# A change to a kernel

A Trainium2 kernel in raw Bass for eight cores. Each change is traced through the code before it is run; then its result is given, and at the end why.

## The inputs

The reference program's inputs, by name, type and shape, before any split over the cores:

~~~text
x: float32 [16, 56, 56, 384]
L0_conv_w_h: float32 [384, 384]
L0_conv_b_h: float32 [384]
L0_conv_w_c: float32 [384, 384]
L0_conv_b_c: float32 [384]
L0_conv_w_r1: float32 [384, 96]
L0_conv_b_r1: float32 [96]
L0_conv_w_r2: float32 [96, 1152]
L0_conv_b_r2: float32 [1152]
L0_conv_w_p: float32 [384, 384]
L0_conv_b_p: float32 [384]
~~~

## The kernel

This version passes the check below. Parts that the changes do not touch are left out, as marked.

~~~python
import numpy as np
import concourse.bass as bass
from concourse import mybir
from contextlib import ExitStack
WINDOW_W, WINDOW_C = 5, 20
LOW, HIGH = WINDOW_C // 2, WINDOW_C - WINDOW_C // 2 - 1
SHIFT_PERIOD = 8
SHIFTS = (-2, -1, 0, 1, 2, 1, 0, -1)
MOVED = tuple(r for r in range(SHIFT_PERIOD) if SHIFTS[r])
STILL = tuple(r for r in range(SHIFT_PERIOD) if not SHIFTS[r])
GROUPS = 32
EPS = 1e-5
TINY = 2.0 ** -63
P = 128
CORES = 8
ERF_TOP = (-2.72614225801306e-10, 2.77068142495902e-08, -2.10102402082508e-06, -5.69250639462346e-05,
           -7.34990630326855e-04, -2.95459980854025e-03, -1.60960333262415e-02)
ERF_LOW = (0.0, 0.0, -1.45660718464996e-05, -2.13374055278905e-04, -1.68282697438203e-03,
           -7.37332916720468e-03, -1.42647390514189e-02)
def geometry(shape):
    B, H, W, C = shape
    g = dict(B=B, H=H, W=W, C=C, KT=C // P, NPX=H * W, ROWS=8)
    g["PITCH"] = W + 2
    g["CHUNKS"] = H // g["ROWS"]
    g["CPX"] = g["ROWS"] * W
    return g
def edge_rows(C):
    KT, rows, at = C // P, [], 0
    for k in range(KT - 1):
        rows.append((k, P - LOW, LOW, at))
        at += LOW
    for k in range(1, KT):
        rows.append((k, 0, HIGH, at))
        at += HIGH
    return rows, at
def channel_slabs(C):
    KT, each = C // P, P // SHIFT_PERIOD
    def block(t, r):
        return [t * P + q * SHIFT_PERIOD + r for q in range(each)]
    last = [block(KT - 1, r) for r in MOVED]
    more = SHIFT_PERIOD - len(MOVED)
    slabs = [sum([block(t, r) for r in MOVED] + last[more * t:more * (t + 1)], []) for t in range(KT - 1)]
    rest = sum(last[more * (KT - 1):], [])
    return slabs, rest, [c for c in range(C) if c % SHIFT_PERIOD in STILL]
def constant_blob(g):
    C, KT, W, H = g["C"], g["KT"], g["W"], g["H"]
    blobs, at = ([], []), {}
    def put(name, a, blob=0):
        full = np.zeros((P, a.shape[1]), np.float32)
        full[:a.shape[0]] = a
        n = sum(b.shape[1] for b in blobs[blob])
        blobs[blob].append(full)
        at[name] = (n, n + a.shape[1])
    c = np.arange(C)
    per = C // GROUPS
    same = (c[:, None] // per == c[None, :] // per).astype(np.float64)
# ... lines 57 to 69 left out
    for m in range(KT):
        edge = np.zeros((P, P))
        for k, first, count, row in rows:
            if abs(k - m) == 1:
                part = box[k * P + first:k * P + first + count, m * P:(m + 1) * P]
                edge[row:row + count] = part
                edge[P // 2 + row:P // 2 + row + count] = part
        put(f"edge{m}", edge, 1)
    w = np.r_[0:WINDOW_W // 2, W - WINDOW_W // 2:W]
# ... lines 79 to 92 left out
class Steps:
    def __init__(self, eng, sem, per_image, image):
        self.eng, self.sem, self.per, self.base, self.k = eng, sem, per_image, per_image * image, 0
    def __call__(self, ins):
        self.k += 1
        ins.then_inc(self.sem, 1)
    def settle(self):
        self.eng.wait_ge(self.sem, self.base + self.k)
    def then(self, ins):
        self(ins)
        self.settle()
    def end(self):
        assert self.k == self.per, (self.k, self.per)
def build(nc, g, at, xP, whT, whsT, wcT, w_p, w_r1, w_r2, vecs, blob, ones, outP):
    f32, f16, bf16 = mybir.dt.float32, mybir.dt.float16, mybir.dt.bfloat16
    ALU, ACT, AX = mybir.AluOpType, mybir.ActivationFunctionType, mybir.AxisListType
    B, H, W, C, KT, NPX = (g[k] for k in ("B", "H", "W", "C", "KT", "NPX"))
    ROWS, CHUNKS, CPX, PITCH = (g[k] for k in ("ROWS", "CHUNKS", "CPX", "PITCH"))
    assert B == 2
    CQ = w_r1.shape[1]
    BANK = 512
    HALO = 2 * W
    SLAB = ROWS * PITCH
    LEAD = WINDOW_W
    ROW = LEAD + SLAB
    WS = 64.0
    GM = KT * CHUNKS
    NF = 2 * KT
    SLOT = (0, 1, 2, 0, 1, 2, 1)
    SLOTS = 3
    USES = [SLOT.count(s) for s in range(SLOTS)]
    slabs, rest, still = channel_slabs(C)
    FULL, REST = len(slabs), len(rest)
    REST_K = 3 * REST
    NH = FULL * P + REST_K
    EACH = P // SHIFT_PERIOD
    STILL_AT, STILL_STEP = STILL[0], STILL[1] - STILL[0]
    XG0, XG1, XH, XA = 14, 14, 12, 10
    READS = ((0, 1, 2, 3, 4, 5, 6), (6, 5, 4, 0, 1, 2, 3))
    STAGED = (4, 5, 6)
    EDGES, EDGE_N = edge_rows(C)
    LOWROW = P // 2
    EDGE_K = LOWROW + EDGE_N
# ... lines 136 to 138 left out
    with ctx:
        def sb(name, shape, dt=f32):
            return ctx.enter_context(nc.sbuf_tensor(name, shape, dt))
        def sem(name):
            return ctx.enter_context(nc.semaphore(name))
# ... lines 144 to 147 left out
        def part_of_arena(name):
            a = 0
            for other, n in parts.items():
                if other == name:
                    return arena[:, a:a + n]
                a += n
# ... lines 154 to 169 left out
        gated_c = gated[:, 2 * KT * NH:2 * KT * (NH + C)].rearrange("p (t k n) -> p t k n", t=KT, k=2)
        hl = sb("hl", [P, KT, 2, NPX + 2 * HALO], f16)
        sh = sb("sh", [P, SLOTS, 2 * FULL + 1, CPX + 2], f16)
        x1 = sb("x1", [P, CHUNKS, KT, ROW])
        x1_flat = x1[:, :, :, :].rearrange("p c t n -> p (c t n)")
# ... lines 175 to 179 left out
        def ratio_rows(flat):
            return flat.rearrange("p (t n) -> p t n", t=KT)
# ... lines 182 to 186 left out
        image1_sums += [ratio_rows(stg_flat[:, 0:KT * SLAB])]
        image1_sums += [hl[:, :, part, 0:2 * SLAB].bitcast(f32) for part in range(2)]
        low = [ratio_rows(a.bitcast(bf16)) for a in (
            arena[:, 4 * KT * SLAB:4 * KT * SLAB + KT * SLAB // 2],
# ... lines 191 to 216 left out
        hx = sb("hx", [P, 2, KT])
        padv = sb("padv", [P, 2 * KT, 2], f16)
        hp = sb("hp", [CQ, 8])
        ef = sb("ef", [CQ, 2])
# ... lines 221 to 234 left out
        ps_md = ctx.enter_context(nc.psum_tensor("ps_md", [P, 4, BANK], f32))
        ps_nums = ctx.enter_context(nc.psum_tensor("ps_nums", [P, KT, BANK], f32))
# ... lines 237 to 240 left out
        ps_p = ctx.enter_context(nc.psum_tensor("ps_p", [P, BANK], f32))
        fold_ps = [*ps_num, *ps_den]
        spare_edge = sh[:, :, :, :].rearrange("p s k n -> p (s k n)")
        E_N = 2 * SLAB
        second = ratio_rows(spare_edge[:, 4 * E_N:4 * E_N + 2 * KT * ROW].bitcast(f32))
        def squares(done):
            return second if done >= CHUNKS and (done - CHUNKS) % 2 == 0 else xq
        def squares_last(done):
            return max((d + 1 for d in range(done) if squares(d) is squares(done)), default=0)
        buffers = [(sums[:, b, :, :, :], edge[:, b, :, :]) for b in range(2)]
        for b in range(2):
            a, e = (b + 1) * 2 * SLAB, b * 2 * E_N
            buffers.append((hl[:, :, :, a:a + 2 * SLAB].bitcast(f32).rearrange("p t q n -> p q t n"),
                            spare_edge[:, e:e + 2 * E_N].bitcast(f32).rearrange("p (q n) -> p q n", q=2)))
        def buffer(done):
            return buffers[done % 2 if done < CHUNKS else (2, 3, 1, 0)[(done - CHUNKS) % 4]]
        def window_sums(done):
            return buffer(done)[0][:, 0, :, :] if done < CHUNKS else image1_sums[done - CHUNKS]
        def last_use(done):
            return max((d for d in range(done) if buffer(d)[0] is buffer(done)[0]), default=None)
        def lent(t, start, n, parts=P):
            return x1_flat[0:parts, t * NPX + start:t * NPX + start + n]
        def by_tile(a):
            return a.rearrange("p (t n) -> p t n", t=KT)
        wh_in, wp_in = (by_tile(lent(n, 0, KT * C)) for n in range(2))
        wr1 = by_tile(lent(0, 2 * KT * C, KT * CQ))
        def k(name, parts=P):
            a, b = at[name]
            return cst[0:parts, a:b]
        def k16(name):
            a, b = at[name]
            return one16[:, a:b]
# ... lines 273 to 275 left out
        a_ps = ps_p[:, 48:48 + 3 * KT].rearrange("p (m s) -> p m s", s=3)
        b_ps = ps_p[:, 72:72 + 2 * KT].rearrange("p (m k) -> p m k", k=2)
        hc_ps = ps_num[2][0:CQ, 0:1]
        stat1_ps = ps_p[:, 96:96 + 6 * KT].rearrange("p (m s) -> p m s", s=6)
        def rows_of(a, lead):
            return a[:, lead:lead + SLAB].rearrange("p (r w) -> p r w", w=PITCH)[:, :, 0:W]
        def high(a):
            return a.bitcast(bf16).rearrange("p (n h) -> p n h", h=2)[:, :, 1]
        def windows(a):
            return a.rearrange("p (r w) -> p r w", w=PITCH)[:, :, WINDOW_W // 2:WINDOW_W // 2 + W]
        def shifted(eng, slot, times):
            eng.wait_ge(s_sh[slot], 16 * len(MOVES) * times)
            eng.wait_ge(s_shr[slot], 16 * len(REST_MOVES) * times)
        def folded(c):
            return (REST_K if c == FULL else P), (KT + c if c < KT else c - KT)
        def staged(img, d):
            return img > 0 and d in STAGED
        def x_chunk(img, d, part):
            if staged(img, d):
                return stg[:, STAGED.index(d), :, part, :]
            return hl[:, :, part, HALO + d * CPX:HALO + (d + 1) * CPX]
        def x_loaded(img, c):
            return xin[:, c % 2, :, :] if img else first_x[c]
        def x1_rows(kt, c):
            return rows_of(x1[:, c, kt, :], LEAD)
        def ratio_tile(done, n):
            return rows_of(ratio(done)[:, n, :], LEAD)
        def ratio_all(done):
            return ratio(done)[:, :, LEAD:ROW].rearrange("p t (r w) -> p t r w", w=PITCH)[:, :, :, 0:W]
        def all_pixels(banks):
            return banks[:, :, 0:CPX].rearrange("p t (r w) -> p t r w", w=W)
        def pixels(bank):
            return bank.rearrange("p (r w) -> p r w", w=W)
        def ratio(done):
            return ratios[done % len(ratios)]
        s_const = sem("small_const_loaded")
        s_big = sem("ident_and_band_loaded")
        s_edge = sem("edge_matrices_loaded")
        s_w = sem("branch_weights_loaded")
        s_wc = sem("w_c_loaded")
        s_ws = sem("w_h_in_slab_order_loaded")
        s_w2 = sem("w_r2_loaded")
        s_wp = sem("w_p_loaded")
        s_vec = sem("biases_loaded")
        s_one = sem("zeros_and_ones_loaded")
        s_zero = sem("zeros_written")
        s_sR = sem("setup_products")
        s_rw = sem("mean_path_weights_written")
        s_sRc = sem("setup_products_copied")
        s_whi = sem("weights_high_written")
        s_wlo = sem("weights_low_written")
        s_x0 = [sem(f"first_x_loaded{c}") for c in range(CHUNKS)]
        s_x = [sem(f"x_loaded{s}") for s in range(2)]
        s_pl = sem("first_x_low_written")
        s_late = sem("last_of_first_x_low_written")
        s_hi = sem("x_high_written")
        s_pf = sem("x_low_and_stats_written")
        s_sh = [sem(f"shifted_loaded{s}") for s in range(SLOTS)]
        s_shr = [sem(f"shifted_rest_loaded{s}") for s in range(SLOTS)]
        s_pad = sem("pads_written")
        s_c0 = sem("x_stat_steps")
        s_c1 = sem("x1_stat_steps")
        s_ch = sem("gelu_steps")
        s_ca = sem("softmax_steps")
        s_erf = sem("erf_steps")
        s_bs = sem("bias_steps")
        s_m0 = sem("x_moments")
        s_m1 = sem("x1_moments")
        s_g0 = sem("x_group_moments")
        s_g1 = sem("x1_group_moments")
        s_v0 = sem("x_variance")
        s_v1 = sem("x1_variance")
        s_padv = sem("mean_in_parts")
        s_l0 = sem("x_log")
        s_l1 = sem("x1_log")
        s_r0 = sem("x_rstd_first")
        s_r1 = sem("x1_rstd_first")
        s_hx = sem("means_ready")
        s_h = sem("hidden_product")
        s_gel = sem("gelu_ready")
        s_a = sem("logits")
        s_am = sem("logits_less_max")
        s_ae = sem("exponentials")
        s_g = sem("gates_ready")
        s_gh = sem("gated_high_written")
        s_gl = sem("gated_low_written")
        s_gc = sem("w_c_gated")
        s_gz = sem("still_channels_added")
        s_b = sem("bias_product")
        s_br = sem("bias_ready")
        s_f = sem("fold_product")
        s_fd = sem("fold_diagonal")
        s_fh = sem("fold_high")
        s_fl = sem("fold_low")
        s_mm = sem("projected")
        s_yb = sem("mean_taken_off")
        s_me = sem("x1_written")
        s_st1 = sem("x1_stats_written")
        s_stc = sem("staged_copied")
        s_x1z = sem("x1_pads_cleared")
        s_rz = sem("ratio_pads_cleared")
        s_s = [sem(f"sums_written{b}") for b in range(B)]
        s_fix = sem("cut_sums_completed")
        s_q = sem("squares_written")
        s_qw = sem("square_sums_written")
        s_tap = sem("cut_windows_scaled")
        s_sq = sem("sums_squared")
        s_lo = sem("num_sums_low_written")
        s_e = [sem(f"edges_copied{b}") for b in range(2)]
        s_ep = [sem(f"edges_copied_by_pool{b}") for b in range(2)]
        s_el = sem("edges_low_written")
        s_den = sem("den_ready")
        s_num = sem("num_ready")
        s_ln = sem("log_written")
        s_rec = sem("reciprocal_written")
        s_rat = sem("ratio_written")
        s_st = [sem(f"x1_stored{c}") for c in range(CHUNKS)]
        s_acc = [sem(f"ratio_added{b}") for b in range(len(ratios))]
        s_out = sem("last_out_written")
        s_last = sem("last_out_stored")
        def wait(eng, s, value):
            if value > 0:
                eng.wait_ge(s, value)
        ROUND_READ = ("read:0 read:1 read:2 read:3 read:4 read:5 read:6 moments0 lost norm0 pads hidden gate bias",)
        ROUND_FOLD = ("fold:0 late:5 fold:1 late:6 fold:2 fold:3 fold:4 fold:5",)
        ROUND_FIRST = (
# ... lines 402 to 405 left out
            "project:4.0 keep:4.0 read:6 project:4.1 keep:4.1 moments0 lost project:4.2 keep:4.2",
            "project:5.0 keep:5.0 norm0 project:5.1 keep:5.1 project:5.2 keep:5.2 pads hidden",
            "project:6.0 keep:6.0 gate shift:2 project:6.1 keep:6.1 bias project:6.2 keep:6.2",
        )
        ROUND_BOTH = (
# ... lines 411 to 413 left out
        ) + tuple(
            f"tile:{c}.0 tile:{c}.1 tile:{c}.2 window:{c + 2} square:{c + 2} quotient:{c}.0 quotient:{c}.1 quotient:{c}.2 "
            f"project:{c + 2}.0 keep:{c + 2}.0 fix:{c + 2} ssq:{c + 2} project:{c + 2}.1 energy:{c + 2} keep:{c + 2}.1 "
            f"edges:{c + 2} project:{c + 2}.2 keep:{c + 2}.2 "
            + (f"low:{c + 2} window:{c + 2}@2 edge:{c + 2}" if c < CHUNKS - 3 else "") for c in range(CHUNKS - 2))
        LEFT = CHUNKS - 2
        END = CHUNKS - 1
        ROUND_LAST = (
# ... lines 422 to 427 left out
        BY_CHUNK = ("low", "square", "window", "fix", "ssq", "energy", "edges", "edge", "tile", "quotient", "dens", "nums", "logs", "ratio")
        def items(words, i):
            for word in " ".join(words).split():
                word, _, img = word.partition("@")
                what, _, at_ = word.partition(":")
                c, _, n = at_.partition(".")
                c, n = int(c or 0), int(n or 0)
                if what not in BY_CHUNK or c < CHUNKS:
                    yield (what, c, n), int(img or i)
        def rounds(do):
            for words, i in ((ROUND_READ, -1), (ROUND_FOLD, 0), (ROUND_FIRST, 0), (ROUND_BOTH, 1), (ROUND_LAST, 2)):
                for it, img in items(words, i):
                    do(it, img)
        BY_POOL = (0, 1, 2, 4)
        LATE = (5, 6)
        LAST_SLAB = [name for name in at if name.startswith("slab")][-1]
        block = ctx.enter_context(nc.Block())
        def shift(eng, i, c, moves, ready):
            same = [d for d in range(CHUNKS) if SLOT[d] == SLOT[c]]
            prev = [d for d in same if d < c]
            if prev:
                eng.wait_ge(s_mm, GM * i + KT * (prev[-1] + 1))
            elif i:
                eng.wait_ge(s_mm, GM * (i - 1) + KT * (same[-1] + 1))
            for place, row, parts, tiles, src_parts in moves:
                a = HALO + c * CPX - SHIFTS[place] * W
                eng.dma_start(sh[row:row + EACH, SLOT[c], parts, 2:2 + CPX],
                              hl[place:P:SHIFT_PERIOD, tiles, src_parts, a:a + CPX]).then_inc(ready[SLOT[c]], 16)
        MOVES, REST_MOVES = [], []
        for j, place in enumerate(MOVED):
            MOVES.append((place, j * EACH, slice(0, 2 * FULL), slice(0, FULL), slice(0, 2)))
            slab, more = divmod(j, SHIFT_PERIOD - len(MOVED))
            if slab < FULL:
                MOVES.append((place, (len(MOVED) + more) * EACH, slice(2 * slab, 2 * slab + 2), FULL, slice(0, 2)))
            else:
                for copy, part in enumerate((0, 0, 1)):
                    REST_MOVES.append((place, copy * REST + more * EACH, 2 * FULL, FULL, part))
        def shifts(eng, what, c, n, i, moves, ready):
            if what == "moments0" and i < 0:
                eng.wait_ge(s_pf, CHUNKS)
                eng.wait_ge(s_pl, len(BY_POOL))
                shift(eng, 0, 1, moves, ready)
            elif what == "pads":
                eng.wait_ge(s_pad, i + 2)
                shift(eng, i + 1, 0, moves, ready)
                if i < 0:
# ... lines 474 to 484 left out
        def copy_edges(eng, i, c, rows, copied):
            done = CHUNKS * (i - 1) + c
            if i == B:
                eng.wait_ge(s_zero, 3 + 1 + 2)
            wait(eng, s_el, done - 1)
            eng.wait_ge(s_sq, done + 1)
            eng.wait_ge(s_tap, done + 1)
            for kt, first, count, row in rows:
                eng.dma_start(buffer(done)[1][row:row + count, :, :],
                              buffer(done)[0][first:first + count, :, kt, :]).then_inc(copied[done % 2], 16)
        @block.sync
        def _(sp):
            def load_x(c):
                sp.dma_start(first_x[c], x_v[0, READS[0][c]]).then_inc(s_x0[c], 16)
            def load_w(dst, src, ready):
                sp.dma_start(dst, src.rearrange("(t p) n -> p t n", p=P)).then_inc(ready, 16)
            def load_ones(first, last, ready):
                a, b = at[first][0], at[last][1]
                sp.dma_start(one16[:, a:b].bitcast(f32), ones[:, a // 2:b // 2]).then_inc(ready, 16)
# ... lines 504 to 520 left out
            def do(it, i):
# ... lines 522 to 530 left out
                elif what == "staged":
                    sp.wait_ge(s_mm, GM * i)
                    for m, d in enumerate(STAGED):
                        a = HALO + d * CPX
                        sp.dma_start(hl[:, :, :, a:a + CPX], stg[:, m, :, :, :]).then_inc(s_stc, 16)
                elif what == "edges":
                    copy_edges(sp, i, c, EDGES if i < B else EDGES[0::2], s_e)
                elif what == "ratio" and c == CHUNKS - 1:
                    for kt in range(KT):
                        sp.wait_ge(s_out, kt + 1)
                        sp.dma_start(out_v[i - 1, c][:, kt, :],
                                     ratio(CHUNKS * (i - 1) + c)[:, kt, :]).then_inc(s_last, 16)
                elif what == "keep" and n == KT - 1 and (i, c) != (B - 1, CHUNKS - 1):
                    sp.wait_ge(s_me, GM * i + KT * (c + 1))
                    sp.wait_ge(s_x1z, 2)
                    sp.dma_start(out_v[i, c], x1[:, c, :, :]).then_inc(s_st[c], 16)
                shifts(sp, what, c, n, i, MOVES, s_sh)
            rounds(do)
            for c in range(CHUNKS):
                sp.wait_ge(s_st[c], 16 * (B if c < CHUNKS - 1 else B - 1))
            for b in range(len(ratios)):
                sp.wait_ge(s_acc[b], 16 * len(range(b, CHUNKS * B - 1, len(ratios))))
            sp.wait_ge(s_last, 16 * KT)
        @block.gpsimd
        def _(pool):
            def clear_pads(a, done):
                nc.gpsimd.memset(a[:, :, 0:LEAD], 0.0).then_inc(done, 1)
                nc.gpsimd.memset(a[:, :, LEAD:ROW].rearrange("p m (r w) -> p m r w", w=PITCH)[:, :, :, W:PITCH],
                                 0.0).then_inc(done, 1)
            nc.gpsimd.memset(tinyc[:, :], TINY).then_inc(s_zero, 1)
            nc.gpsimd.memset(xq[:, :, :], 0.0).then_inc(s_zero, 1)
            nc.gpsimd.memset(edge[:, :, :, :], 0.0).then_inc(s_zero, 1)
            def do(it, i):
                what, c, n = it
                if what == "moments1" and i == B:
                    pool.wait_ge(s_mm, GM * B)
                    for free in [second, *(ed for _, ed in buffers[2:])]:
                        nc.gpsimd.memset(free, 0.0).then_inc(s_zero, 1)
                elif what == "clear":
                    pool.wait_ge(s_mm, GM)
                    pool.wait_ge(s_f, NF * B)
                    pool.wait_ge(s_stc, 16 * len(STAGED))
                    for r in ratios:
                        clear_pads(r, s_rz)
                elif what == "quotient" and n == KT - 1:
                    done = CHUNKS * (i - 1) + c
                    pool.wait_ge(s_rat, KT * (done + 1))
                    pool.wait_ge(s_st[c], 16 * i)
                    pool.dma_start(out_v[i - 1, c], ratio(done), accum_op=ALU.add).then_inc(s_acc[done % len(ratios)], 16)
                elif what == "edges" and i == B:
                    copy_edges(pool, i, c, EDGES[1::2], s_ep)
                elif what == "ratio" and c < CHUNKS - 1:
                    done = CHUNKS * (i - 1) + c
                    pool.wait_ge(s_st[c], 16 * i)
                    pool.wait_ge(s_rat, GM + KT * (c + 1))
                    pool.dma_start(out_v[i - 1, c], ratio(done), accum_op=ALU.add).then_inc(s_acc[done % len(ratios)], 16)
                elif what == "read" and i < 0:
                    if c in BY_POOL:
                        pool.wait_ge(s_hi, c + 1)
                        nc.gpsimd.tensor_tensor(x_chunk(0, READS[0][c], 1), first_x[c], x_chunk(0, READS[0][c], 0),
                                                ALU.subtract).then_inc(s_pl, 1)
                elif what == "gate" and i < 0:
                    pool.wait_ge(s_sR, 3)
                    pool.wait_ge(s_wlo, 1)
                    clear_pads(x1[:, :, :, :].rearrange("p c t n -> p (c t) n"), s_x1z)
                shifts(pool, what, c, n, i, REST_MOVES, s_shr)
            rounds(do)
        def rstd_start(act, s_v, s_l, s_r, var, lnv, rs, i):
            act.wait_ge(s_v, i + 1)
            nc.scalar.activation(lnv[:, :], var[:, :], ACT.Ln).then_inc(s_l, 1)
            act.wait_ge(s_l, i + 1)
            nc.scalar.activation(rs[:, :], lnv[:, :], ACT.Exp, scale=-0.5).then_inc(s_r, 1)
        @block.scalar
        def _(act):
            nc.scalar.preload_act_table_set("natural_log_exp_and_others")
            def branch(s, dst, f):
                act.wait_ge(s_sR, 1 + 2 * s)
                nc.scalar.activation(dst[:, :, :], by_tile(ps_num[s][:, 0:KT * CQ]), ACT.Copy,
                                     scale=f).then_inc(s_rw, 1)
            def do(it, i):
                what, c, n = it
                if what == "norm0":
                    img = i + 1
                    rstd_start(act, s_v0, s_l0, s_r0, var0, lnv0, rs0, img)
                elif what == "pads":
                    img = i + 1
                    act.wait_ge(s_padv, img + 1)
                    if img:
                        act.wait_ge(s_mm, GM * i + KT)
                        for s in range(SLOTS):
                            shifted(act, s, USES[s] * img)
                    for a in (0, HALO + NPX):
                        nc.scalar.copy(hl[:, :, :, a:a + HALO],
                                       padv[:, 0:KT, :].unsqueeze(3).to_broadcast([P, KT, 2, HALO]))
                    nc.scalar.copy(sh[:, 0, 0:2 * FULL, 1:2],
                                   padv[:, KT:KT + FULL, :].rearrange("p t k -> p (t k)").unsqueeze(2))
                    for a, b, part in ((0, 2 * REST, 0), (2 * REST, REST_K, 1)):
                        ins = nc.scalar.copy(sh[a:b, 0, 2 * FULL, 1:2], padv[a:b, KT + FULL, part:part + 1])
                    ins.then_inc(s_pad, 1)
                    if img == 0:
                        branch(1, r_c, 1.0)
                        act.wait_ge(s_wp, 16)
                        nc.scalar.activation(wp16[:, :, 0, :], wp_in, ACT.Copy, scale=WS).then_inc(s_whi, 1)
                elif what == "norm1":
                    rstd_start(act, s_v1, s_l1, s_r1, var1, lnv1, rs1, i - 1)
                elif what == "gate":
                    act.wait_ge(s_am, i + 2)
                    nc.scalar.activation(al[:, :, :], al[:, :, :], ACT.Exp).then_inc(s_ae, 1)
                    act.wait_ge(s_g, i + 2)
                    act.wait_ge(s_pf, CHUNKS * (i + 2))
                    act.wait_ge(s_pl, len(BY_POOL))
                    act.wait_ge(s_ws, 16)
                    act.wait_ge(s_wc, 16)
                    for kt in range(KT):
                        nc.scalar.activation(gated_h[:, kt, 0, :], wh[:, kt, 0:NH], ACT.Copy,
                                             scale=gA[:, kt:kt + 1]).then_inc(s_gh, 1)
                    for kt in range(KT):
                        nc.scalar.activation(wcg[:, kt, :], wc[:, kt, :], ACT.Copy,
                                             scale=gB[:, kt:kt + 1]).then_inc(s_gc, 1)
                    for kt in range(KT):
                        act.wait_ge(s_gz, KT * (i + 1) + kt + 1)
                        nc.scalar.copy(gated_c[:, kt, 0, :], wcg[:, kt, :]).then_inc(s_gh, 1)
                elif what == "fold":
                    if c < KT:
                        act.wait_ge(s_f, NF * i + c + 1)
                    else:
                        act.wait_ge(s_fd, KT * i + c - KT + 1)
                    n, q = folded(c)
                    nc.scalar.activation(w16[0:n, i, c, 0, :], fold_ps[c % len(fold_ps)][0:n, 0:C], ACT.Copy,
                                         scale=rsw[0:n, q:q + 1]).then_inc(s_fh, 1)
                elif what == "read":
                    img, d = i + 1, READS[i + 1][c]
                    if img:
                        act.wait_ge(s_x[c % 2], 16 * (c // 2 + 1))
                    else:
                        act.wait_ge(s_x0[c], 16)
                    if img and c == 0:
                        act.wait_ge(s_pl, len(BY_POOL))
                        act.wait_ge(s_late, len(LATE))
                        act.wait_ge(s_pf, CHUNKS)
                    if img and not staged(img, d):
                        act.wait_ge(s_mm, GM * i + KT * (d + 1))
                        for e in ((0, 1) if d == 0 else (d + 1,)):
                            nth = sum(1 for f in range(e) if SLOT[f] == SLOT[e])
                            shifted(act, SLOT[e], (USES[SLOT[e]] * i + nth + 1))
                    nc.scalar.copy(x_chunk(img, d, 0), x_loaded(img, c)).then_inc(s_hi, 1)
                    if i < 0 and c == CHUNKS - 1:
                        branch(0, r_h, 2.0)
                elif what == "keep":
                    m = KT * c + n
                    act.wait_ge(s_mm, GM * i + m + 1)
                    if c == 0:
                        act.wait_ge(s_br, i + 1)
                        nc.scalar.activation(yb[:, n:n + 1], ps_m[m % 2][:, 0:1], ACT.Identity, bias=bsum[:, n:n + 1],
                                             scale=-1.0 / WS).then_inc(s_yb, 1)
                        act.wait_ge(s_yb, KT * i + n + 1)
                    if n == 0 and i:
                        act.wait_ge(s_st[c], 16)
                    if i:
                        act.wait_ge(s_s[0], KT * c + n + 1)
                        act.wait_ge(s_q, KT * c + n + 1)
                    a = 1 if c == 0 else 0
                    nc.scalar.activation(x1_rows(n, c), pixels(ps_m[m % 2][:, a:a + CPX]), ACT.Identity,
                                         bias=yb[:, n:n + 1], scale=1.0 / WS,
                                         accum_out=st1[:, n, 0, c:c + 1]).then_inc(s_me, 1)
                    act.wait_ge(s_me, GM * i + m + 1)
                    nc.scalar.activation(pixels(squared[:, :]), x1_rows(n, c), ACT.Square,
                                         accum_out=st1[:, n, 1, c:c + 1]).then_inc(s_st1, 1)
# ... lines 699 to 707 left out
                elif what == "ssq":
                    done = CHUNKS * (i - 1) + c
                    act.wait_ge(s_fix, done + 1)
                    if i == B:
                        act.wait_ge(s_mm, GM * B)
                        if last_use(done) is not None:
                            act.wait_ge(s_num, KT * (last_use(done) + 1))
                    for kt in range(KT):
                        ins = nc.scalar.activation(buffer(done)[0][:, 0, kt, :], window_sums(done)[:, kt, :], ACT.Square,
                                                   bias=nb5[:, kt:kt + 1], scale=rs1[:, kt:kt + 1])
                    ins.then_inc(s_sq, 1)
                elif what == "tile":
                    done = CHUNKS * (i - 1) + c
# ... lines 721 to 731 left out
                elif what == "logs":
                    done = CHUNKS * (i - 1) + c
                    act.wait_ge(s_acc[done % len(ratios)], 16 * (done // len(ratios)))
                    if c == CHUNKS - 1:
                        for n in range(KT):
                            r = ratio_tile(done, n)
                            act.wait_ge(s_den, KT * done + n + 1)
                            nc.scalar.activation(r, pixels(ps_dens[:, n, 0:CPX]), ACT.Ln, bias=tinyc[:, :],
                                                 scale=float(WINDOW_W)).then_inc(s_ln, 1)
                            act.wait_ge(s_ln, GM + c + n + 1)
                            nc.scalar.activation(r, r, ACT.Exp, scale=-1.0).then_inc(s_rec, 1)
                        return
                    act.wait_ge(s_den, KT * (done + 1))
                    r = ratio_all(done)
                    nc.scalar.activation(r, all_pixels(ps_dens), ACT.Ln, bias=tinyc[:, :],
                                         scale=float(WINDOW_W)).then_inc(s_ln, 1)
                    act.wait_ge(s_ln, GM + c + 1)
                    nc.scalar.activation(r, r, ACT.Exp, scale=-1.0).then_inc(s_rec, 1)
            act.wait_ge(s_zero, 3)
            rounds(do)
        def newton(step, var, rs, tmp):
            step.then(nc.vector.tensor_tensor(tmp[:, :], rs[:, :], rs[:, :], ALU.mult))
            step.then(nc.vector.scalar_tensor_tensor(tmp[:, :], var[:, :], -0.5, tmp[:, :], ALU.mult, ALU.mult))
            step.then(nc.vector.scalar_tensor_tensor(rs[:, :], tmp[:, :], 1.5, rs[:, :], ALU.add, ALU.mult))
        @block.vector
        def _(dve):
            chains = {}
            def bias_sum():
                dve.wait_ge(s_vec, 16)
                nc.vector.tensor_scalar(bias2[:, :], cols[:, 0, :], 2.0, None, ALU.mult).then_inc(s_sRc, 1)
                dve.wait_ge(s_sRc, 1)
                nc.vector.tensor_tensor(bias2[:, :], bias2[:, :], cols[:, 1, :], ALU.add).then_inc(s_sRc, 1)
            def setup():
                dve.wait_ge(s_sR, 2)
                nc.vector.tensor_tensor(hconst[:, :], hc_ps, br1[:, :], ALU.add).then_inc(s_sRc, 1)
                dve.wait_ge(s_sRc, 3)
            def in_parts(step, mp):
                halves = high(mp[:, :, :, :].rearrange("p t k s -> p (t k s)")).rearrange(
                    "p (t k s) -> p t k s", k=3, s=2)
                step.then(nc.vector.tensor_tensor(mp[:, :, 1, :], mp[:, :, 0, :], halves[:, :, 0, :], ALU.subtract))
                return nc.vector.tensor_tensor(mp[:, :, 2, :], mp[:, :, 1, :], halves[:, :, 1, :], ALU.subtract)
            def joined(step, gs, ps, share):
                step.then(nc.vector.tensor_reduce(gs[:, :, :], ps.rearrange("p m (k s) -> p m s k", s=2), AX.X,
                                                  ALU.add))
                step.then(nc.vector.tensor_scalar(gs[:, :, :], gs[:, :, :], share, None, ALU.mult))
            def moments(step, st, mp, tmp):
                for kt in range(KT):
                    ins = nc.vector.bn_aggr(mp[:, kt, 0, :], st[:, kt, :, :].rearrange("p c s -> p (c s)"))
                step.then(ins)
                step.then(nc.vector.tensor_tensor(tmp[:, 0:KT], mp[:, :, 0, 0], mp[:, :, 0, 0], ALU.mult))
                step.then(nc.vector.tensor_tensor(mp[:, :, 0, 1], mp[:, :, 0, 1], tmp[:, 0:KT], ALU.add))
            def do(it, i):
                what, c, n = it
                if what == "read":
                    img, d, m = i + 1, READS[i + 1][c], CHUNKS * (i + 1) + c
                    src = x_loaded(img, c)
                    if m == CHUNKS - 1:
                        bias_sum()
                    dve.wait_ge(*((s_x[c % 2], 16 * (c // 2 + 1)) if img else (s_x0[c], 16)))
                    for kt in range(KT):
                        ins = nc.vector.bn_stats(st0[:, kt, d, :], src[:, kt, :])
                    if d in (0, CHUNKS - 1):
                        e, a = (0, 0) if d == 0 else (2, CPX - 2 * W)
                        ins = nc.vector.tensor_reduce(rows[:, :, e:e + 2], src[:, :, a:a + 2 * W].rearrange(
                            "p t (r w) -> p t r w", w=W), AX.X, ALU.add)
                    if img or c not in BY_POOL + LATE:
                        dve.wait_ge(s_hi, m + 1)
                        ins = nc.vector.tensor_tensor(x_chunk(img, d, 1), src, x_chunk(img, d, 0), ALU.subtract)
                    ins.then_inc(s_pf, 1)
                elif what == "lost":
                    img = i + 1
# ... lines 803 to 805 left out
                    step.then(nc.vector.tensor_tensor(
                        rows[:, :, :], rows[:, :, :], k("lost").unsqueeze(1).to_broadcast([P, KT, 4]), ALU.mult))
                    step.then(nc.vector.tensor_reduce(lost[:, :], rows[:, :, :], AX.X, ALU.add))
                elif what == "moments0":
# ... lines 810 to 815 left out
                elif what == "norm0":
# ... lines 817 to 823 left out
                    nc.vector.tensor_scalar(var0[:, :], var0[:, :], 0.0, EPS, ALU.max, ALU.add).then_inc(s_v0, 1)
                    step(nc.vector.tensor_copy(padv[:, :, 0], gs0[:, :, 0]))
                    step.then(nc.vector.tensor_tensor(hx[:, 1, :], mp0[:, :, 0, 0], gs0[:, 0:KT, 0], ALU.subtract))
                    nc.vector.tensor_tensor(padv[:, :, 1], gs0[:, :, 0], padv[:, :, 0], ALU.subtract).then_inc(s_padv, 1)
                    step.then(nc.vector.tensor_tensor(hx[:, 0, :], hx[:, 1, :], lost[:, :], ALU.subtract))
                    step.then(nc.vector.scalar_tensor_tensor(hx[:, 0, :], gs0[:, 0:KT, 0], k("lost_share"),
# ... lines 830 to 833 left out
                    for s in range(2):
                        ins = nc.vector.tensor_tensor(hx[:, s, :], hx[:, s, :], rs0[:, 0:KT], ALU.mult)
                    ins.then_inc(s_hx, 1)
                    step2(nc.vector.scalar_tensor_tensor(sd0[:, :], var0[:, 0:KT], WS * WS, rs0[:, 0:KT], ALU.mult,
                                                         ALU.mult))
# ... lines 839 to 874 left out
                elif what == "gate":
# ... lines 876 to 878 left out
                    step.then(nc.vector.tensor_reduce(mx[:, :], al[:, :, :], AX.X, ALU.max))
                    nc.vector.tensor_tensor(al[:, :, :], al[:, :, :], mx[:, :].unsqueeze(2).to_broadcast([P, KT, 3]),
                                            ALU.subtract).then_inc(s_am, 1)
                    dve.wait_ge(s_ae, i + 2)
# ... lines 883 to 917 left out
                elif what == "fold":
# ... lines 919 to 927 left out
                    n, q = folded(c)
                    a, b, part = (REST, 2 * REST, 0) if c == FULL else (0, n, 1)
                    nc.vector.scalar_tensor_tensor(w16[a:b, i, c, part, :], m[a:b, 0:C], rsw[a:b, q:q + 1],
                                                   w16[a:b, i, c, 0, :], ALU.mult, ALU.subtract).then_inc(s_fl, 1)
                elif what == "moments1":
                    j = i - 1
                    step = Steps(dve, s_c1, XG1, j)
                    dve.wait_ge(s_st1, GM * (j + 1))
                    step.then(nc.vector.tensor_reduce(mp1[:, :, 0, :], st1[:, :, :, :], AX.X, ALU.add))
                    step.then(nc.vector.tensor_scalar(mp1[:, :, 0, :], mp1[:, :, 0, :], 1.0 / NPX, None, ALU.mult))
                    in_parts(step, mp1).then_inc(s_m1, 1)
                    chains["x1"] = step
                elif what == "norm1":
# ... lines 941 to 951 left out
                    step(nc.vector.tensor_scalar(nb1[:, :], nb1[:, :], -1.0, None, ALU.mult))
                    step(nc.vector.tensor_tensor(cut5[:, :, :], gs1[:, :, 0].unsqueeze(2).to_broadcast([P, KT, 4]),
                                                 k("missed").unsqueeze(1).to_broadcast([P, KT, 4]), ALU.mult))
                    step.settle()
                    step.end()
                elif what == "window":
# ... lines 958 to 967 left out
                    for kt in range(KT):
                        dve.wait_ge(s_me, GM * (i - 1) + KT * c + kt + 1)
                        nc.vector.tensor_tensor_scan(window_sums(done)[:, kt, :], x1[:, c, kt, LEAD:ROW],
                                                     x1[:, c, kt, 0:SLAB], 0.0, ALU.add,
                                                     ALU.subtract).then_inc(s_s[i - 1], 1)
                elif what == "fix":
# ... lines 974 to 976 left out
                    for side in range(2):
                        a = WINDOW_W // 2 + side * (W - 2)
                        ins = nc.vector.tensor_tensor(
                            short[:, :, :, a:a + 2], short[:, :, :, a:a + 2],
                            cut5[:, :, 2 * side:2 * side + 2].unsqueeze(2).to_broadcast([P, KT, ROWS, 2]), ALU.add)
                    ins.then_inc(s_fix, 1)
                elif what == "energy":
                    done = CHUNKS * (i - 1) + c
                    if i == B:
                        dve.wait_ge(s_mm, GM * B)
                        if last_use(done) is not None:
                            dve.wait_ge(s_num, KT * (last_use(done) + 1))
# ... lines 989 to 995 left out
                    for side in range(2):
                        a = WINDOW_W // 2 + side * (W - 2)
                        ins = nc.vector.tensor_tensor(
                            cut[:, :, :, a:a + 2], cut[:, :, :, a:a + 2],
                            k("taps")[:, 2 * side:2 * side + 2].unsqueeze(1).unsqueeze(1).to_broadcast(
                                [P, KT, ROWS, 2]), ALU.mult)
                    ins.then_inc(s_tap, 1)
                elif what == "low":
                    done = CHUNKS * (i - 1) + c
                    dve.wait_ge(s_sq, done + 1)
                    dve.wait_ge(s_fl, NF * B)
                    S = buffer(done)[0][:, 0, :, :].rearrange("p t n -> p (t n)")
# ... lines 1008 to 1024 left out
                elif what == "ratio":
                    done = CHUNKS * (i - 1) + c
                    dve.wait_ge(s_num, KT * (done + 1 if c < CHUNKS - 1 else done))
                    dve.wait_ge(s_rec, GM + c + (1 if c < CHUNKS - 1 else 0))
                    for n in range(KT):
                        if c == CHUNKS - 1:
                            dve.wait_ge(s_num, KT * done + n + 1)
                            dve.wait_ge(s_rec, GM + c + n + 1)
                        r = ratio_tile(done, n)
                        nc.vector.scalar_tensor_tensor(r, pixels(ps_num[n][:, 0:CPX]), TINY, r, ALU.add,
                                                       ALU.mult).then_inc(s_rat, 1)
                        if c == CHUNKS - 1:
                            dve.wait_ge(s_rat, GM + KT * c + n + 1)
                            nc.vector.tensor_tensor(r, r, x1_rows(n, c), ALU.add).then_inc(s_out, 1)
            rounds(do)
        @block.tensor
        def _(pe):
            def group_moments(dst, mp, kinds):
                for q, (kind, m) in enumerate((kind, m) for kind in kinds for m in range(KT)):
                    near = [t for t in range(KT) if f"{kind}{t}{m}" in at]
                    for t in near:
                        last = nc.tensor.matmul(dst[:, q, :], k16(f"{kind}{t}{m}"),
                                                high(mp[:, t, :, :].rearrange("p k s -> p (k s)")),
                                                start=(t == near[0]), stop=(t == near[-1]))
                return last
            def branch(s, src):
                for n in range(KT):
                    for t in range(KT):
                        last = nc.tensor.matmul(ps_num[s][:, n * CQ:(n + 1) * CQ], src[:, t, n * P:(n + 1) * P],
                                                wr1[:, t, :], start=(t == 0), stop=(t == KT - 1))
                last.then_inc(s_sR, 1)
            def bank(done, n, q):
                if q:
                    return (ps_dens[:, n, :] if done >= CHUNKS else ps_den[(KT * done + n) % 2])[:, 0:CPX]
                return ps_num[n][:, 0:CPX]
            def own_channels(done, n, q):
# ... lines 1061 to 1065 left out
                S = buffer(done)[0]
                if done < CHUNKS - 1 and q == 0:
                    nc.tensor.matmul(bank(done, n, q), k16("band"), windows(high(S[:, q, n, :])), start=True, stop=False)
                    nc.tensor.matmul(bank(done, n, q), k16("band"), windows(low[done % 2][:, n, :]), start=False,
                                     stop=False)
                else:
                    nc.tensor.matmul(bank(done, n, q), k("band32"), windows(S[:, q, n, :]), start=True, stop=False)
            def near_channels(done, n, q):
                edges = buffer(done)[1]
                nc.tensor.matmul(bank(done, n, q), k16(f"edge{n}")[0:EDGE_K, :], windows(high(edges[0:EDGE_K, q, :])),
                                 start=False, stop=True).then_inc(s_den if q else s_num, 1)
            def keep_busy(times, a):
                for _ in range(times):
                    nc.tensor.matmul(ps_m[0][:, 0:CPX], a[:, 0:P], a[:, P:P + CPX], start=True, stop=True)
# ... lines 1080 to 1088 left out
            def do(it, i):
# ... lines 1090 to 1119 left out
                elif what == "bias":
                    pe.wait_ge(s_wlo, 1)
                    pe.wait_ge(s_ca, XA * (i + 2))
                    for m in range(KT):
                        for t in range(KT):
                            for part in range(2):
                                last = nc.tensor.matmul(b_ps[:, m, :], wp16[:, t, part, m * P:(m + 1) * P], u16[:, t, :],
                                                        start=(t == 0 and part == 0), stop=(t == KT - 1 and part == 1))
                    last.then_inc(s_b, 1)
                elif what == "fold":
# ... lines 1130 to 1140 left out
                elif what == "project":
                    m = KT * c + n
                    wait(pe, s_me, GM * i + m - 1)
                    if n == 0:
                        nth = sum(1 for e in range(c) if SLOT[e] == SLOT[c])
                        shifted(pe, SLOT[c], (USES[SLOT[c]] * i + nth + 1))
                        if c == 0:
                            pe.wait_ge(s_pad, i + 1)
                            pe.wait_ge(s_pf, CHUNKS * (i + 1))
                            pe.wait_ge(s_pl, len(BY_POOL))
                            pe.wait_ge(s_late, len(LATE))
                        if c == STAGED[0]:
                            wait(pe, s_stc, 16 * len(STAGED) * i)
                    e = 1 if c == 0 else 0
                    a = HALO + c * CPX
                    terms = [(f, wpart, xpart) for f in range(NF) for wpart, xpart in ((0, 0), (1, 0), (0, 1))
                             if f != FULL or wpart == xpart]
                    for t, (f, wpart, xpart) in enumerate(terms):
                        if m == 0 and wpart == xpart:
                            pe.wait_ge(s_fl, NF * i + f + 1)
                        k_rows, _ = folded(f)
                        rhs = (sh[0:k_rows, SLOT[c], 2 * f + xpart, 2 - e:2 + CPX] if f < KT
                               else hl[:, f - KT, xpart, a - e:a + CPX])
                        last = nc.tensor.matmul(ps_m[m % 2][:, 0:CPX + e], w16[0:k_rows, i, f, wpart, n * P:(n + 1) * P],
                                                rhs, start=(t == 0), stop=(t == len(terms) - 1))
                    last.then_inc(s_mm, 1)
                elif what == "tile":
                    done = CHUNKS * (i - 1) + c
# ... lines 1169 to 1181 left out
                elif what == "dens":
                    done = CHUNKS * (i - 1) + c
                    pe.wait_ge(s_tap, done + 1)
                    if c == 0:
                        pe.wait_ge(s_me, GM * B)
                    pe.wait_ge(s_ln, GM + c)
                    for n in range(KT):
                        own_channels(done, n, 1)
# ... lines 1190 to 1192 left out
                elif what == "nums":
                    done = CHUNKS * (i - 1) + c
                    pe.wait_ge(s_sq, done + 1)
                    pe.wait_ge(s_rat, GM + KT * c)
                    if c == CHUNKS - 1:
                        for n in range(KT):
                            own_channels(done, n, 0)
                            near_channels(done, n, 0)
                    else:
                        for n in range(KT):
                            own_channels(done, n, 0)
# ... lines 1204 to 1206 left out
def kernel(x, L0_conv_w_h, L0_conv_b_h, L0_conv_w_c, L0_conv_b_c, L0_conv_w_r1, L0_conv_b_r1, L0_conv_w_r2,
# ... lines 1208 to 1211 left out
    B, H, W, C = x.shape
    per = B // CORES
    g = geometry((per, H, W, C))
    (blob, ones), at = constant_blob(g)
    n, KT, q = g["CHUNKS"], g["KT"], g["CPX"]
# ... lines 1217 to 1229 left out
    cores = [dict(xP=np.ascontiguousarray(xP[c * per:(c + 1) * per]), **shared) for c in range(CORES)]
    nc = bacc.Bacc("TRN2", target_bir_lowering=False, num_devices=CORES)
    args = {name: nc.dram_tensor(f"in_{name}", a.shape, mybir.dt.from_np(a.dtype), kind="ExternalInput").ap()
            for name, a in cores[0].items()}
    row = WINDOW_W + g["ROWS"] * g["PITCH"]
    args["outP"] = nc.dram_tensor("out_xP", (per, n, P, KT * row), mybir.dt.float32, kind="ExternalOutput").ap()
# ... lines 1236 to 1242 left out
~~~

## The check

Each version is built for the chip and then run in the instruction-level simulator with its race detector on. The run must end, and the outputs must be finite and agree with the reference within bounds. A version can fail by a data race, a semaphore race, a deadlock, NaN or inf, wrong values, a read of memory that it has not written, or a refusal by the build. The simulator fills memory that was never written with NaN and refuses most reads of bytes that still belong to an earlier tile.

## Change 1, to the kernel above

~~~diff
--- before.py
+++ after.py
@@ -333,6 +333,7 @@
         s_sh = [sem(f"shifted_loaded{s}") for s in range(SLOTS)]
         s_shr = [sem(f"shifted_rest_loaded{s}") for s in range(SLOTS)]
         s_pad = sem("pads_written")
+        s_padc = sem("pads_copied_by_pool")
         s_c0 = sem("x_stat_steps")
         s_c1 = sem("x1_stat_steps")
         s_ch = sem("gelu_steps")
@@ -589,6 +590,27 @@
                         pool.wait_ge(s_hi, c + 1)
                         nc.gpsimd.tensor_tensor(x_chunk(0, READS[0][c], 1), first_x[c], x_chunk(0, READS[0][c], 0),
                                                 ALU.subtract).then_inc(s_pl, 1)
+                elif what == "pads":
+                    img = i + 1
+                    pool.wait_ge(s_padv, img + 1)
+                    if img:
+                        pool.wait_ge(s_mm, GM * i + KT)
+                        for s in range(SLOTS):
+                            shifted(pool, s, USES[s] * img)
+                    for a in (0, HALO + NPX):
+                        nc.gpsimd.tensor_copy(hl[:, :, :, a:a + HALO],
+                                              padv[:, 0:KT, :].unsqueeze(3).to_broadcast([P, KT, 2, HALO])
+                                              ).then_inc(s_padc, 1)
+                        pool.wait_ge(s_padc, 4 * img + (1 if a == 0 else 2))
+                    nc.gpsimd.tensor_copy(sh[:, 0, 0:2 * FULL, 1:2],
+                                          padv[:, KT:KT + FULL, :].rearrange("p t k -> p (t k)").unsqueeze(2)
+                                          ).then_inc(s_padc, 1)
+                    pool.wait_ge(s_padc, 4 * img + 3)
+                    nc.gpsimd.tensor_copy(sh[0:2 * REST, 0, 2 * FULL, 1:2],
+                                          padv[0:2 * REST, KT + FULL, 0:1]).then_inc(s_padc, 1)
+                    pool.wait_ge(s_padc, 4 * img + 4)
+                    nc.gpsimd.tensor_copy(sh[2 * REST:REST_K, 0, 2 * FULL, 1:2],
+                                          padv[2 * REST:REST_K, KT + FULL, 1:2]).then_inc(s_pad, 1)
                 elif what == "gate" and i < 0:
                     pool.wait_ge(s_sR, 3)
                     pool.wait_ge(s_wlo, 1)
@@ -614,19 +636,6 @@
                     rstd_start(act, s_v0, s_l0, s_r0, var0, lnv0, rs0, img)
                 elif what == "pads":
                     img = i + 1
-                    act.wait_ge(s_padv, img + 1)
-                    if img:
-                        act.wait_ge(s_mm, GM * i + KT)
-                        for s in range(SLOTS):
-                            shifted(act, s, USES[s] * img)
-                    for a in (0, HALO + NPX):
-                        nc.scalar.copy(hl[:, :, :, a:a + HALO],
-                                       padv[:, 0:KT, :].unsqueeze(3).to_broadcast([P, KT, 2, HALO]))
-                    nc.scalar.copy(sh[:, 0, 0:2 * FULL, 1:2],
-                                   padv[:, KT:KT + FULL, :].rearrange("p t k -> p (t k)").unsqueeze(2))
-                    for a, b, part in ((0, 2 * REST, 0), (2 * REST, REST_K, 1)):
-                        ins = nc.scalar.copy(sh[a:b, 0, 2 * FULL, 1:2], padv[a:b, KT + FULL, part:part + 1])
-                    ins.then_inc(s_pad, 1)
                     if img == 0:
                         branch(1, r_c, 1.0)
                         act.wait_ge(s_wp, 16)
~~~

### Trace

1. The hunks in order.
 - A new semaphore `s_padc`.
 - A new Pool branch `what == "pads"`. It waits on `s_padv`, `s_mm`, `s_sh` and `s_shr`. It makes five copies from `padv`: two into the `hl` halos, one into `sh[:, 0, 0:2*FULL, 1:2]`, and two into the `2*FULL` plane of `sh`. The first four increment `s_padc` and the last increments `s_pad`.
 - On ACT, the same waits and copies are removed. `branch(1, r_c, 1.0)` and the `wp16` write stay.

2. Sizes. `MOVED` is (0,1,3,4,5,7) and `STILL` is (2,6). The PSUM tensors `ps_md` (4 banks), `ps_nums` (KT) and `ps_p` (1) fit eight banks with KT = 3. So FULL = 2, EACH = 16, `rest` holds 2 blocks, REST = 32, REST_K = 96. `SLOT` has seven entries, so CHUNKS = 7 and GM = 21. The semaphores add up to a little over 100 against the 256 on the core, of which some are reserved, so one more fits.

3. Operand legality. All destinations and sources are f16 in SBUF. The Trainium skill's PSUM page bars GpSimd only from PSUM, which is not touched here. Shapes: the halo is [128,3,2,HALO] from a broadcast of the same shape. The `sh` column is [128,4,1] from `padv[:, 3:5, :]`, flattened to [128,4] and given a last dim. The rest copies cover partitions 0:64 and 64:96, each [n,1] on both sides. Values go f16 to f16, so they do not change.

4. Does `s_padc` count right? Image 0: the first halo gives 1 (wait 1), the second 2 (wait 2), the `sh` column 3 (wait 3), rest 0:64 gives 4 (wait 4), and the last copy increments `s_pad` to 1. Image 1 starts at 4: waits 5, 6, 7, 8, then `s_pad` is 2. Each wait needs every increment made so far, by one engine. The last copy starts only after the other four are complete, so `s_pad` covers all five even though the Q7 cores do not hold each other back between instructions.

5. Does Pool block itself? For image 1 it waits `s_shr` for all image-0 uses, and Pool issues those DMAs itself. Part of `shifts` is left out. The printed line in it for `"pads"` is `eng.wait_ge(s_pad, i + 2)`, and Pool calls `shifts` on the same item. In the old code Pool stopped there until ACT had raised `s_pad`, and ACT raised it only after the same `s_sh`/`s_shr` counts. Had any image-0 shift come after "pads" on either queue, that code would hang, and it ends. So all those shifts precede this item. The new wait comes at the same item, just before a wait that already implied it.

6. Could the other new waits close a cycle? `s_mm >= GM*0 + 3` needs PE's chunk 0 of image 0, which needs `s_pad >= 1`, shift 0 and the setup. Pool's later "gate" work (`s_x1z`) was already behind `s_pad` 1. `s_padv` comes from DVE after `s_v0`, and `s_v0` needs the reads and PE's moments. For image 1 the READS include chunk 0, whose ACT copy waits `s_mm >= 3` and shifts of image 0 that step 5 places earlier. No link leads back to the new branch.

7. Does `s_pad` lose an implied order? From ACT it also meant that all ACT copies of x into `hl` were done. Image 1: `s_padv` 2 follows DVE's reads, each behind `dve.wait_ge(s_hi, m + 1)`, up to 14, so both halves are still covered, the staged chunks too. Image 0: DVE skips `s_hi` for chunks 0, 1, 2, 4, 5, 6.

8. Image 0 followed further. Shift 0 reads the halo, chunk 0 and the first two rows of chunk 1. Before it, at "moments0", both queues waited `s_pf >= 7` and `s_pl >= 4`. Pool's subtracts waited `s_hi` up to 5 and DVE's chunk 3 waited 4. So high and low of chunks 0 to 4 are ordered. Shifts into chunks 5 and 6 belong to reused slots (4 is slot 1, 5 slot 2, 6 slot 1) and wait `s_mm`, which follows PE's `s_late` and `s_fl` waits. The fold path runs through ACT's `s_fh`, later in ACT's FIFO than its x copies. The high halves of 5 and 6 are covered.

9. Can DVE overwrite `padv` for image 1 while Pool still reads image 0's? READS[1][3] is chunk 0, unstaged, so ACT waits `s_mm >= 3` before its `s_hi`. PE project 0 waited `s_pad >= 1`, which follows all Pool reads. DVE waits that `s_hi` before norm0 of image 1. The chain Pool, PE, ACT, DVE is complete.

10. Overwrites in image 1. The halo was read by image-0 shift DMAs, all waited through `shifted(pool, s, USES[s])`, and at column HALO-1 by PE chunk 0 (e = 1), covered by `s_mm >= 3`. Column 1 of slot 0 is read only by chunk 0, under the same wait. Shift DMAs write `2:2+CPX`, disjoint bytes. The reader for image 1 waits `s_pad >= 2`.

11. What does ACT lose with its removed waits? In image 0, `wp16` and `r_c` are written without `s_padv`, but norm0 on ACT still waits `s_v0`, which follows DVE's x reads and moments. Between `s_v0` and `s_padv` DVE handles only small statistics tiles (`hx`, `gs0`, `mp0`, `padv`). Gate keeps `s_am`, `s_g`, `s_pf`, `s_pl`, `s_ws` and `s_wc`. In image 1 the lost waits guarded the halos and slot 0. Later ACT writes into `hl` are chunk copies with their own `shifted` waits, and ssq at i == B waits `s_mm >= 42`.

12. Later reuse of `hl` and `sh`. Pool's memset of the `sh` views waits `s_mm >= GM*B`, and PE had waited `s_pad` 2. `image1_sums` overlays the front halo. Its head waits are left out, but its data wait `s_me` of image 1 follows that image's `s_mm`, hence `s_pad` 2 and chunk 0's read.

13. Weighing. No counting fault, missing order or cycle was found. The riskiest new access is DVE's rewrite of `padv` against Pool's read, closed by `pe.wait_ge(s_pad, i + 1)` with ACT's `s_mm` wait before `s_hi`. The next is Pool's wait for its own `s_shr`, closed by `eng.wait_ge(s_pad, i + 2)` at the same item. The forecast is that the check passes, with a small residue for the left-out lines.

Verdict before the run: it passes the check (chance of passing: 90 in 100).

### Result

The version passed the check. It also gave the right result on a Trainium2 chip.

## Why change 1 passed

A near version failed with a data race:

~~~text
RaceCondition: Serialization hazard (Pool instruction with Q7 core 4 reading SBUF partitions 64-79 then Pool instruction with Q7 core 0 reading SBUF partitions 64-79): the earlier instruction is Pool instruction #21 and engine Pool is only synchronized with Pool instructions through #12 when the current instruction issues; two Q7 cores both reading, or both writing, the same 16 SBUF partitions at the same time can corrupt data and hang the Pool engine (seen on trn2 hardware). Make the Pool engine wait for the earlier instruction's completion before it issues the current one.
Earlier instruction:
[cut]
~~~

From that version to this one:

~~~diff
--- before.py
+++ after.py
@@ -334,4 +334,5 @@
         s_shr = [sem(f"shifted_rest_loaded{s}") for s in range(SLOTS)]
         s_pad = sem("pads_written")
+        s_padc = sem("pads_copied_by_pool")
         s_c0 = sem("x_stat_steps")
         s_c1 = sem("x1_stat_steps")
@@ -599,10 +600,16 @@
                     for a in (0, HALO + NPX):
                         nc.gpsimd.tensor_copy(hl[:, :, :, a:a + HALO],
-                                       padv[:, 0:KT, :].unsqueeze(3).to_broadcast([P, KT, 2, HALO]))
+                                              padv[:, 0:KT, :].unsqueeze(3).to_broadcast([P, KT, 2, HALO])
+                                              ).then_inc(s_padc, 1)
+                        pool.wait_ge(s_padc, 4 * img + (1 if a == 0 else 2))
                     nc.gpsimd.tensor_copy(sh[:, 0, 0:2 * FULL, 1:2],
-                                   padv[:, KT:KT + FULL, :].rearrange("p t k -> p (t k)").unsqueeze(2))
-                    for a, b, part in ((0, 2 * REST, 0), (2 * REST, REST_K, 1)):
-                        ins = nc.gpsimd.tensor_copy(sh[a:b, 0, 2 * FULL, 1:2], padv[a:b, KT + FULL, part:part + 1])
-                    ins.then_inc(s_pad, 1)
+                                          padv[:, KT:KT + FULL, :].rearrange("p t k -> p (t k)").unsqueeze(2)
+                                          ).then_inc(s_padc, 1)
+                    pool.wait_ge(s_padc, 4 * img + 3)
+                    nc.gpsimd.tensor_copy(sh[0:2 * REST, 0, 2 * FULL, 1:2],
+                                          padv[0:2 * REST, KT + FULL, 0:1]).then_inc(s_padc, 1)
+                    pool.wait_ge(s_padc, 4 * img + 4)
+                    nc.gpsimd.tensor_copy(sh[2 * REST:REST_K, 0, 2 * FULL, 1:2],
+                                          padv[2 * REST:REST_K, KT + FULL, 1:2]).then_inc(s_pad, 1)
                 elif what == "gate" and i < 0:
                     pool.wait_ge(s_sR, 3)
~~~

The tightest place is the last Pool copy, into `sh[2 * REST:REST_K, 0, 2 * FULL, 1:2]`. REST is 2 blocks of 16, or 32, so it starts at partition 64 and ends before 96. The deciding rule is a settled fact: Q7 cores are counted from the operand's start partition. Core 0 therefore serves partitions 64-79 in this copy, while in a copy that starts at 0 and covers 128 partitions core 4 serves them. All copies read `padv`, so two cores could read the same 16 partitions at once.

The near version had no waits between its copies. Its message names that pair, core 4 then core 0 on 64-79. Instruction #21 is likely the `sh[:, 0, 0:2 * FULL, 1:2]` copy: the copy on 0:64 uses only cores 0 to 3, and the halo copies come earlier.

Here that `sh` copy increments `s_padc`, and `pool.wait_ge(s_padc, 4 * img + 3)` completes it before the two rest copies. `pool.wait_ge(s_padc, 4 * img + 4)` also completes the 0:64 copy. Behind the shifted copy, Pool's call of `shifts` has `eng.wait_ge(s_pad, i + 2)`, so `clear_pads`, which starts at partition 0 again, cannot meet it.

The trace in hindsight. Step 4 decided it: it showed that each wait needs every earlier increment, so the last copy starts with the other four complete. It used this for `s_pad` coverage and never considered that the start at 64 moves the core map. The order that protects the kernel was found, its reason was not.

Step 13 is false in "The riskiest new access is DVE's rewrite of `padv`": the near version's race is Pool against Pool, before the copy on 64:96. The recounts in steps 4, 7, 8 and 9 agree with the code.

Steps 5 and 7 lean partly on left-out parts of `shifts` and `norm0`; the pass settles for the simulator that no hang or reported race arises there. The chip run gave the right result.

To carry over. When copies move to Pool, compare each Pool instruction's start partition with those of the earlier ones; where they differ and the partitions overlap, check for a wait on the earlier one's completion, even if both only read.
